# A change to a kernel

A Trainium2 kernel in raw Bass. Each change is traced through the code before it is run; then its result is given, and at the end why.

## The inputs

From the reference program:

~~~python
kernel_name = 'mk_decoder_preln_d1_seqx_r8_f0fbf6'
~~~

The reference program's inputs, by name, type and shape:

~~~text
x: float32 [4, 512, 128]
ctx_1024: float32 [4, 77, 128]
L0_attn_W_query: float32 [128, 128]
L0_attn_W_key: float32 [128, 128]
L0_attn_W_value: float32 [128, 128]
L0_xattn_fm_w: float32 [8, 8]
L0_xattn_fm_b: float32 [8]
L0_xattn_fc_w: float32 [128, 256]
L0_xattn_fc_b: float32 [128]
L0_ffn_Wqkv: float32 [6, 128, 3072]
L0_ffn_q_scale: float32 [6, 64]
L0_ffn_k_scale: float32 [6, 64]
L0_ffn_Wo: float32 [6, 1024, 128]
L0_ffn_ln_g: float32 [6, 128]
L0_ffn_ln_b: float32 [6, 128]
L0_ffn_W1: float32 [6, 128, 682]
L0_ffn_b1: float32 [6, 682]
L0_ffn_W2: float32 [6, 341, 128]
L0_ffn_b2: float32 [6, 128]
~~~

## The kernel

This version passes the check below. Parts that the changes do not touch are left out, as marked.

~~~python
from contextlib import ExitStack
import numpy as np
import concourse.bass as bass
from concourse import mybir
ALU = mybir.AluOpType
ACT = mybir.ActivationFunctionType
AX = mybir.AxisListType
F32 = mybir.dt.float32
BF16 = mybir.dt.bfloat16
I32 = mybir.dt.int32
P = 128
D = 128
BATCH, SEQ = 4, 512
GPB = SEQ // P
DEPTH = 6
NIT = DEPTH * BATCH
HEADS, DH = 16, 64
INNER = HEADS * DH
WIN = 32
PAIRS = HEADS // 2
FF = 341
FCH = [(0, 128), (128, 128), (256, FF - 256)]
CTX = 77
XH, XE, XF = 16, 8, 16
ATT_SCALE = 1.0 / float(np.sqrt(128.0))
# ... lines 26 to 32 stand in the diff
    f = np.float32
    half = np.arange(0, DH, 2, dtype=f)
    inv_freq = (f(1.0) / np.power(f(10000.0), half / f(DH))).astype(f)
    t = np.arange(SEQ, dtype=f)
    ang = (t[:, None] * inv_freq[None, :]).astype(f).astype(np.float64)
    base = ((half + f(0.4 * DH)) / f(1.4 * DH)).astype(f)
    power = ((t - SEQ // 2) / f(WIN // 2)).astype(f)
# ... lines 40 to 69 left out
def need(eng, semaphore, value):
    if isinstance(value, int) and value <= 0:
        return
    eng.wait_ge(semaphore, value)
# ... lines 74 to 81 left out
def bcast(ap, axis, n):
    u = ap.unsqueeze(axis)
    shape = list(u.shape)
    shape[axis] = n
    return u.broadcast_to(shape)
# ... lines 87 to 90 left out
        def sb(name, shape, dt=F32):
            return ctx.enter_context(nc.sbuf_tensor(name, shape, dt))
# ... lines 93 to 122 left out
def front(nc, part, a, k):
    bank, stream, skip, ident, identb, maskb, rot = (
        k[n] for n in ("bank", "stream", "skip", "ident", "identb", "maskb", "rot"))
    def sb(name, shape, dt=F32):
        return part.enter_context(nc.sbuf_tensor("front_" + name, shape, dt))
    def sem(name):
        return part.enter_context(nc.semaphore("front_" + name))
# ... lines 130 to 177 left out
    s_x, s_w, s_zero, s_bd, s_id = sem("x_in"), sem("weights_in"), sem("bd_zeroed"), sem("bd_in"), sem("ident_made")
    s_const, s_nb, s_prep, s_prepped = sem("const_ready"), sem("fmbn_ready"), sem("prep_made"), sem("prep_out")
    s_xn, s_xnT_p, s_xnT = sem("xn_ready"), sem("xnT_made"), sem("xnT_ready")
    s_qp_p, s_qp, s_va_p, s_va = sem("qp_made"), sem("qp_ready"), sem("va_made"), sem("va_ready")
    s_sc, s_nm, s_pa, s_paT_p, s_paT = sem("scores_made"), sem("max_ready"), sem("p_ready"), sem("pT_made"), sem("pT_ready")
    s_pv, s_att = sem("pv_made"), sem("att_added")
    s_cxs, s_cxT_p, s_cxT, s_zk, s_ek, s_zr, s_vx, s_kx = (
        sem(n) for n in ("cxs_ready", "cxT_made", "cxT_ready", "zk_made", "ek_ready", "zrow_ready", "vx_ready", "kx_ready"))
    s_zq, s_eq = sem("zq_made"), sem("eq_ready")
    s_xs, s_xd, s_xp, s_xm, s_xpT_p, s_xpT = (
        sem(n) for n in ("xscores_made", "xdiff_ready", "xp_ready", "xsum_ready", "xpT_made", "xpT_ready"))
    s_xav, s_xon, s_xoT_p, s_xoT, s_fc, s_xadd = (
        sem(n) for n in ("xav_made", "xon_ready", "xoT_made", "xoT_ready", "fc_made", "xatt_added"))
    s_link = sem("dve_link")
# ... lines 192 to 203 left out
    with nc.Block() as block:
        @block.sync
        def _(sp):
            for b in range(BATCH):
                sp.dma_start(stream[:, GPB * b:GPB * (b + 1), :], x_d[:, GPB * b:GPB * (b + 1), :]).then_inc(s_x, 16)
            for dst, src in consts[:7]:
                sp.dma_start(dst, src).then_inc(s_w, 16)
            sp.wait_ge(s_zero, 1)
            with nc.allow_non_contiguous_dma(reason="8 x 8 transposed blocks"):
                for h in range(XH):
                    r = slice(XE * h, XE * h + XE)
                    sp.dma_start(bd[r, r], a["L0_xattn_fm_w"].rearrange("e d -> d e")).then_inc(s_bd, 16)
        @block.gpsimd
        def _(pool):
# ... lines 218 to 226 left out
            for layer in range(DEPTH):
                for n, scl in enumerate((qscl, kscl)):
                    pool.tensor_tensor(
                        rot[:, layer, 2 * n:2 * n + 2, :].rearrange("p k (j d) -> p (k j) d", d=DH),
                        table[:, 2 * n:2 * n + 2, :].rearrange("p k (j d) -> p (k j) d", d=DH),
                        bcast(scl[:, layer, :], 1, 2 * GPB), ALU.mult).then_inc(s_const, 1)
# ... lines 233 to 336 left out
        def _(act):
            for dst, src in consts[7:]:
                act.dma_start(dst, src).then_inc(s_w, 16)
# ... lines 340 to 344 left out
            act.copy(fcT[:, :, :].rearrange("p c o -> p (c o)"), bank[0][:, 2 * P:4 * P]).then_inc(s_prepped, 1)
            act.wait_ge(s_nb, 1)
            with act.Fori(0, BATCH) as b:
                act.wait_ge(s_xnT_p, cnt(b, 2, 1))
                act.copy(xnT[:, :], bank[0][:, :]).then_inc(s_xnT, 1)
                act.wait_ge(s_qp_p, cnt(b, 1, 1))
                act.copy(qp[:, :], bank[1][:, :]).then_inc(s_qp, 1)
                act.wait_ge(s_va_p, cnt(b, 1, 1))
                act.copy(va[:, :, :].rearrange("p j d -> p (j d)"), bank[2][:, :]).then_inc(s_va, 1)
                act.copy(cxs[:, :], cx[:, b, :]).then_inc(s_cxs, 1)
                for i in range(GPB):
# ... lines 356 to 365 left out
                    act.copy(paT[:, i % 2, 0:w], tb[:, 0:w]).then_inc(s_paT, 1)
                act.wait_ge(s_cxT_p, cnt(b, 1, 1))
                act.copy(cxT[:, :], bank[2][:, 0:CTX]).then_inc(s_cxT, 1)
# ... lines 369 to 377 left out
                act.copy(xnT[:, :], bank[0][:, :]).then_inc(s_xnT, 1)
# ... lines 379 to 382 left out
                for n in range(N + 3):
# ... lines 384 to 389 left out
                    if 1 <= n < N + 1:
# ... lines 391 to 394 left out
                        act.copy(xpT[:, m % 2, :], bank[5 + m % 2][0:CTX, :]).then_inc(s_xpT, 1)
                    if n >= 3 and (n - 3) % NJ == NJ - 1:
                        g = (n - 3) // NJ
                        act.wait_ge(s_xoT_p, cnt(b, GPB, g + 1))
                        act.copy(xoT[:, :, :].rearrange("p c o -> p (c o)"), bank[1][:, 0:2 * P]).then_inc(s_xoT, 1)
        @block.vector
        def _(dve):
            links = [0]
            def link(ins, wait=True):
                links[0] += 1
                ins.then_inc(s_link, 1)
                if wait:
                    dve.wait_ge(s_link, links[0])
            dve.wait_ge(s_x, 16 * BATCH)
            dve.wait_ge(s_w, 16 * len(consts))
            with dve.Fori(0, BATCH) as b:
# ... lines 411 to 423 left out
                for i in range(GPB):
# ... lines 425 to 427 left out
                    dve.scalar_tensor_tensor(out=tile(i), in0=bank[2 * (i % 2)][:, 0:P], scalar=ainv[:, i:i + 1],
                                             in1=tile(i), op0=ALU.mult, op1=ALU.add).then_inc(s_att, 1)
# ... lines 430 to 437 left out
                dve.tensor_tensor(zrow[:, :], bank[2][0:CTX, 2 * P:3 * P], fmrow[:, :], ALU.add).then_inc(s_zr, 1)
                N = GPB * NJ
                for n in range(N + 4):
                    if n < N:
# ... lines 442 to 446 left out
                        dve.tensor_tensor(xd[:, n % 2, :].rearrange("p (h s) -> p h s", h=4), sc,
                                          bcast(xmax[:, n % 2, :], 2, CTX), ALU.subtract).then_inc(s_xd, 1)
                    if 1 <= n < N + 1:
# ... lines 450 to 452 left out
                        dve.tensor_reduce(xsum[:, g % 2, 4 * c:4 * c + 4],
                                          xp[:, m % 2, :].rearrange("p (h s) -> p h s", h=4),
                                          AX.X, ALU.add).then_inc(s_xm, 1)
                    if n >= 2 and (n - 2) % NJ == NJ - 1 and n - 2 < N:
# ... lines 457 to 462 left out
                        dve.tensor_tensor(xon[:, :, :], bank[7][:, 0:XH * XF].rearrange("p (h f) -> p h f", h=XH),
                                          bcast(xinv[:, :], 2, XF), ALU.mult).then_inc(s_xon, 1)
                    if n >= 4 and (n - 4) % NJ == NJ - 1:
                        g = (n - 4) // NJ
                        dve.wait_ge(s_fc, cnt(b, GPB, g + 1))
                        link(dve.tensor_tensor(tile(g), bank[2][:, 0:D], tile(g), ALU.add))
                        dve.tensor_tensor(tile(g), tile(g), fcb[:, :], ALU.add).then_inc(s_xadd, 1)
                dve.wait_ge(s_xadd, cnt(b, GPB, GPB))
                link(dve.tensor_copy(skip[:, bass.ds(b * GPB, GPB), :], stream[:, bass.ds(b * GPB, GPB), :]))
# ... lines 472 to 474 left out
def stack(nc, part, a, k, out):
    bank, stream, skip, ident, identb, maskb, rot = (
        k[n] for n in ("bank", "stream", "skip", "ident", "identb", "maskb", "rot"))
    def sb(name, shape, dt=F32):
# ... lines 479 to 485 stand in the diff
    w1 = sb("w1", [P, 2 * FF])
    w2 = sb("w2", [P, 3, D])
# ... lines 488 to 494 stand in the diff
    ssq = sb("ssq", [P, 2, 2 * HEADS])
    nrm = sb("nrm", [P, 2, 2 * HEADS])
    ntmp = sb("ntmp", [P, 2 * HEADS])
    qT = sb("qT", [P, PAIRS, P])
    kT = sb("kT", [P, PAIRS, WIN + SEQ])
    v_own = sb("v_own", [P, GPB, INNER])
    v_back = sb("v_back", [P, GPB, INNER])
# ... lines 502 to 509 left out
    f_x = sb("f_x", [P, GPB, D])
    f_xT = sb("f_xT", [P, SEQ + 1])
    f_n = sb("f_n", [P, GPB, D])
    f_nT = sb("f_nT", [P, SEQ])
    f_g = sb("f_g", [P, SEQ])
    f_h = sb("f_h", [P, 3, SEQ])
    st = sb("st", [P, GPB, 6])
    mv = sb("mv", [P, GPB, 2])
    lw = sb("lw", [P, 3, GPB])
    names = dict(
        zeroed="edges_zeroed", wq_in="wq_in", wk_in="wk_in", wv_in="wv_in", wo_in="wo_in", wf_in="ffn_weights_in",
        xs_r="xs_ready", xt_p="xT_made", xt_r="xT_ready", proj="proj_made", ab="cos_sin_ready", sqr="squares_ready",
# ... lines 522 to 531 stand in the diff
            self.it, self.j = it, j
        def on(self, off):
            return not isinstance(self.it, int) or 0 <= GPB * self.it + self.j + off < GPB * NIT
        def count(self, per, off, c):
            return self.it * (per * GPB) + (per * (self.j + off) + c)
        def idx(self, off):
            return (self.j + off) % GPB
        def slot(self, off):
            return (self.it * GPB + (self.j + off)) % (BATCH * GPB)
        def par(self, off):
            return (self.j + off) % 2
    def round_on(it, back):
# ... lines 544 to 550 stand in the diff
            body(it)
        with eng.Fori(2, LAST_LOOP) as it:
            body(it)
        for it in (NIT, NIT + 1):
            body(it)
    with nc.Block() as block:
        @block.sync
        def _(sp):
            def load(layer, part_no):
                w = w_d["Wqkv"][layer, :, :]
                cols = slice(INNER * part_no, INNER * (part_no + 1))
                sp.dma_start(wqkv[:, cols], w[:, cols]).then_inc(s[("wq_in", "wk_in", "wv_in")[part_no]], 16)
            def load_wo(layer):
                sp.dma_start(wo[:, :, :], w_d["Wo"][layer, :, :].rearrange("(c p) d -> p c d", p=P)).then_inc(s["wo_in"], 16)
            def load_ffn(layer):
                sp.dma_start(w1[:, :], w_d["W1"][layer, :, :]).then_inc(s["wf_in"], 16)
                w2_d = w_d["W2"][layer, :, :]
                sp.dma_start(w2[:, 0:2, :], w2_d[0:2 * P, :].rearrange("(c p) d -> p c d", p=P)).then_inc(s["wf_in"], 16)
                lo, m = FCH[2]
                sp.dma_start(w2[0:m, 2, :], w2_d[lo:lo + m, :]).then_inc(s["wf_in"], 16)
                col = lambda v, n: v.rearrange("(p o) -> p o", o=1)
                sp.dma_start(lng[:, :], col(w_d["ln_g"][layer, :], 1)).then_inc(s["wf_in"], 16)
                sp.dma_start(lnb[:, :], col(w_d["ln_b"][layer, :], 1)).then_inc(s["wf_in"], 16)
                b1 = w_d["b1"][layer, :]
                for n in range(2):
# ... lines 576 to 596 stand in the diff
        @block.tensor
        def _(pe):
            front_job = [None]
            def shared_bank(reader, value):
# ... lines 601 to 603 left out
            def transpose_x(q):
                if not q.on(1):
                    return
                shared_bank("xt_r", q.count(1, 1, 1))
                pe.wait_ge(s["xs_r"], q.count(1, 1, 1))
                pe.transpose(bank[7][:, 0:P], xs[:, q.par(1), :], ident[:, :]).then_inc(s["xt_p"], 1)
            def ffn_job(q, n):
                if not round_on(q.it, 2):
                    return
                row = q.it - 2
# ... lines 614 to 622 left out
                if n == 0:
                    pe.wait_ge(s["fx"], row + 1)
                    for c in range(GPB):
                        last = pe.transpose(b7[:, P * c:P * c + P], f_x[:, c, :], ident[:, :])
                elif n == 1:
                    pe.wait_ge(s["f1"], row + 1)
                    for c in range(GPB):
                        last = pe.transpose(b7[:, P * c:P * c + P], f_xT[:, P * c:P * c + P], ident[:, :])
                elif n == 2:
                    pe.wait_ge(s["wf_in"], weights_due(q.it, 2, DMAS_FFN))
                    pe.wait_ge(s["f3"], row + 1)
                    for c in range(GPB):
                        last = pe.transpose(b7[:, P * c:P * c + P], f_n[:, c, :], ident[:, :])
                elif n < 9:
                    c, value = (n - 3) // 2, (n - 3) % 2
                    lo, m = FCH[c]
                    if n == 3:
                        pe.wait_ge(s["f4"], row + 1)
                    col = lo if value else FF + lo
                    last = pe.matmul(b7[0:m, :], w1[:, col:col + m], f_nT[:, :], start=True, stop=True)
                else:
# ... lines 644 to 655 stand in the diff
                        need(pe, s["pT_r"], q.count(2, -4, half + 1))
                    else:
                        pe.wait_ge(s["qkT_r"], q.count(4, -2, half + 1))
                    for c in range(4):
                        pair = 4 * half + c
                        last = pe.transpose(bank[2 + half][:, P * c:P * c + P],
                                            qk_c[:, q.par(-2), kind, P * pair:P * pair + P], ident[:, :])
                    last.then_inc(s["qkT_p"], 1)
            def scores(q, half):
                b = bank[4 + half]
                if half == 0:
                    need(pe, s["av_r"], q.count(2, -4, 2))
                else:
                    need(pe, s["sub"], q.count(2, -3, 2))
# ... lines 670 to 687 left out
            def transpose_prob(q, half):
                pe.wait_ge(s["pn"], q.count(2, -3, half + 1))
                if q.on(-4):
                    pe.wait_ge(s["aT_r"], q.count(2, -4, half + 1))
                else:
                    need(pe, s["qkT_r"], q.count(4, -2, 3 + half))
# ... lines 694 to 697 left out
            def attend(q, half):
                if half == 0:
                    b = bank[6]
                    need(pe, s["av_r"], q.count(2, -4, 1))
                else:
                    b = bank[4]
                    if q.on(-2):
                        pe.wait_ge(s["sub"], q.count(2, -2, 1))
# ... lines 706 to 712 stand in the diff
                    pair = 4 * half + c
                    for w in range(4):
                        for hp in range(2):
                            half_w, wpar = w // 2, w % 2
                            r = slice(64 * half_w, 64 * half_w + 64)
                            v = (v_own if wpar else v_back)[r, j, DH * (2 * pair + hp):DH * (2 * pair + hp + 1)]
                            last = pe.matmul(b[WIN * w:WIN * w + WIN, DH * (2 * c + hp):DH * (2 * c + hp + 1)],
# ... lines 720 to 722 left out
            def transpose_att(q, half):
                pe.wait_ge(s["av_r"], q.count(2, -4, half + 1))
                if q.on(-2):
                    pe.wait_ge(s["qkT_r"], q.count(4, -2, 3 + half))
                else:
                    need(pe, s["pT_r"], q.count(2, -4, half + 1))
# ... lines 729 to 732 left out
            def out_proj(q):
                shared_bank("added", q.count(1, -4, 1))
                pe.wait_ge(s["aT_r"], q.count(2, -4, 2))
                if q.j == 0:
                    pe.wait_ge(s["wo_in"], weights_due(q.it, 1, 1))
                for c in range(PAIRS):
# ... lines 739 to 756 stand in the diff
            def body(it):
                first = Step(it, 0)
                if isinstance(it, int) and it > NIT:
                    front_job[0] = (s["added"], first.count(1, -5, 1))
                else:
                    front_job[0] = (s["xt_r"], first.count(1, 0, 1))
# ... lines 763 to 799 stand in the diff
        def _(act):
            def copy_x(q):
                if not q.on(2):
                    return
                need(act, s["xt_p"], q.count(1, 0, 1))
                act.copy(xs[:, q.par(2), :], stream[:, q.slot(2), :]).then_inc(s["xs_r"], 1)
            def shift_x(q):
# ... lines 807 to 814 stand in the diff
                kind, half = n // 2, n % 2
                act.wait_ge(s["qkT_p"], q.count(4, -2, n + 1))
                need(act, s["sc"], q.count(2, -3, 2))
                src = bank[2 + half][:, :].rearrange("p (c t) -> p c t", c=4)
                if kind == 0:
                    dst = qT[:, 4 * half:4 * half + 4, :]
                else:
                    lo = WIN + P * q.idx(-2)
                    dst = kT[:, 4 * half:4 * half + 4, lo:lo + P]
                act.copy(dst, src).then_inc(s["qkT_r"], 1)
            def store_attT(q, half):
                act.wait_ge(s["aT_p"], q.count(2, -4, half + 1))
                need(act, s["wo_p"], q.count(1, -5, 1))
                act.copy(attT[:, 4 * half:4 * half + 4, :].rearrange("p c t -> p (c t)"),
                         bank[2 + half][:, :]).then_inc(s["aT_r"], 1)
            def store_probT(q, half):
                act.wait_ge(s["pT_p"], q.count(2, -3, half + 1))
                need(act, s["av"], q.count(2, -4, 2))
                act.copy(pT[:, 4 * half:4 * half + 4, :].rearrange("p c t -> p (c t)"),
                         bank[2 + half][:, :]).then_inc(s["pT_r"], 1)
            def exponentials(q, half):
                act.wait_ge(s["sub"], q.count(2, -2, half + 1))
                need(act, s["pT_p"], q.count(2, -4, half + 1))
                act.activation(prob[:, q.par(-2), 512 * half:512 * half + 512], sdif[:, half, :],
                               ACT.Exp).then_inc(s["ex"], 1)
            def store_att(q, half):
                act.wait_ge(s["av"], q.count(2, -3, half + 1))
# ... lines 842 to 855 stand in the diff
                row = q.it - 2
                if n in (0, 1, 2, 3, 5, 7):
                    act.wait_ge(s["f_p"], row * FJOBS + (n + 1))
                if n == 0:
                    act.copy(f_xT[0:64, 0:SEQ], bank[7][0:64, :])
                    act.copy(f_xT[64:P, 1:SEQ + 1], bank[7][64:P, :]).then_inc(s["f1"], 1)
                elif n == 1:
                    act.copy(f_x[:, :, :].rearrange("p j d -> p (j d)"), bank[7][:, :]).then_inc(s["f2"], 1)
                elif n == 2:
                    act.activation(f_nT[:, :], bank[7][:, :], ACT.Identity, bias=lnb[:, 0:1],
                                   scale=lng[:, 0:1]).then_inc(s["f4"], 1)
                elif n in (3, 5, 7):
                    c = (n - 3) // 2
                    m = FCH[c][1]
                    if c > 0:
# ... lines 871 to 876 stand in the diff
                act.wait_ge(s["added"], (it - 1) * GPB)
                act.copy(f_x[:, :, :], stream[:, bass.ds(((it - 2) % BATCH) * GPB, GPB), :]).then_inc(s["fx"], 1)
            def body(it):
                copy_row(it)
# ... lines 881 to 917 stand in the diff
            rounds(act, body)
        @block.gpsimd
        def _(pool):
            def normalise(q, kind):
                pool.wait_ge(s["nr"], q.count(1, -1, 1))
                pool.wait_ge(s["rotd"], q.count(2, -1, kind + 1))
                x = qk_c[:, q.par(-1), kind, :].rearrange("p (h d) -> p h d", d=DH)
                pool.tensor_tensor(x, x, bcast(nrm[:, q.par(-1), HEADS * kind:HEADS * (kind + 1)], 2, DH),
                                   ALU.mult).then_inc(s["qkn"], 1)
            def normalise_prob(q, half):
                pool.wait_ge(s["ps"], q.count(2, -2, half + 1))
                x = prob[:, q.par(-2), 512 * half:512 * half + 512].rearrange("p (c s) -> p c s", s=64)
                pool.tensor_tensor(x, x, bcast(pinv[:, half, :], 2, 64), ALU.mult).then_inc(s["pn"], 1)
            def rotate(q, kind):
                pool.wait_ge(s["ab"], q.count(4, 0, 2 * kind + 2))
                x = qk_c[:, q.par(0), kind, :]
                pool.tensor_tensor(x, x, qk_s[:, q.par(0), kind, :], ALU.add).then_inc(s["rotd"], 1)
            def body(it):
                for j in range(GPB):
                    q = Step(it, j)
# ... lines 938 to 952 stand in the diff
            links = [0]
            def link(ins):
                links[0] += 1
                ins.then_inc(s["link"], 1)
                return links[0]
            def linked(n):
                dve.wait_ge(s["link"], n)
            norm_link = [0]
            def norm_step(q, n):
                if not q.on(-1):
                    return
                w, y = ssq[:, q.par(-1), :], nrm[:, q.par(-1), :]
                if n == 0:
                    dve.wait_ge(s["red"], q.count(4, -1, 4))
                    norm_link[0] = link(dve.tensor_scalar(w, w, 1e-24, None, ALU.max))
                    return
                linked(norm_link[0])
                if n == 1:
                    need(dve, s["qkn"], q.count(2, -3, 2))
                    norm_link[0] = link(rsqrt_guess(dve, y, w))
                    return
                ins = rsqrt_step(dve, (n - 2) % 3, y, w, ntmp[:, :])
                if n == 10:
                    ins.then_inc(s["nr"], 1)
                else:
                    norm_link[0] = link(ins)
            def score_max(q, half):
                dve.wait_ge(s["sc"], q.count(2, -2, half + 1))
                b = bank[4 + half][:, :].rearrange("p (c s) -> p c s", s=64)
                return link(dve.tensor_reduce(smax[:, half, :], b, AX.X, ALU.max))
            def score_sub(q, half, after):
                linked(after)
                need(dve, s["ex"], q.count(2, -3, half + 1))
                b = bank[4 + half][:, :].rearrange("p (c s) -> p c s", s=64)
                dve.tensor_tensor(sdif[:, half, :].rearrange("p (c s) -> p c s", s=64), b,
                                  bcast(smax[:, half, :], 2, 64), ALU.subtract).then_inc(s["sub"], 1)
            def prob_sum(q, half):
                dve.wait_ge(s["ex"], q.count(2, -2, half + 1))
                x = prob[:, q.par(-2), 512 * half:512 * half + 512].rearrange("p (c s) -> p c s", s=64)
                return link(dve.tensor_reduce(psm[:, half, :], x, AX.X, ALU.add))
            def prob_inv(q, half, after):
                linked(after)
                need(dve, s["pn"], q.count(2, -3, half + 1))
                dve.reciprocal(pinv[:, half, :], psm[:, half, :]).then_inc(s["ps"], 1)
            def add_attention(q):
                dve.wait_ge(s["wo_p"], q.count(1, -4, 1))
                x = stream[:, q.slot(-4), :]
                dve.tensor_tensor(x, bank[7][:, 0:D], x, ALU.add).then_inc(s["added"], 1)
            def cos_part(q, n):
                kind, half = n // 2, n % 2
                dve.wait_ge(s["sqr"], q.count(4, 0, n + 1))
                need(dve, s["qkT_p"], q.count(4, -2, 2 * kind + 2))
                dve.tensor_tensor(
                    qk_c[:, q.par(0), kind, 512 * half:512 * half + 512].rearrange("p (h d) -> p h d", d=DH),
                    bank[n % 2][:, :].rearrange("p (h d) -> p h d", d=DH),
                    bcast(table(q, 2 * kind), 1, 8), ALU.mult)
            def sin_part(q, n):
                kind, half = n // 2, n % 2
                b = bank[n % 2][:, :].rearrange("p (h r d) -> p h r d", r=2, d=DH // 2)
                dst = qk_s[:, q.par(0), kind, 512 * half:512 * half + 512].rearrange("p (h r d) -> p h r d", r=2, d=DH // 2)
                dve.tensor_tensor(dst[:, :, ::-1, :], b,
                                  bcast(table(q, 2 * kind + 1).rearrange("p (r d) -> p r d", r=2), 1, 8),
                                  ALU.mult).then_inc(s["ab"], 1)
            def table(q, kind):
                layer = q.it // BATCH
                lo = (layer * 4 + kind) * (GPB * DH) + q.j * DH
                flat = rot[:, :, :, :].rearrange("p l k n -> p (l k n)")
                return flat[:, lo:lo + DH] if isinstance(lo, int) else flat[:, bass.ds(lo, DH)]
            def square_sum(q, n):
                dve.wait_ge(s["sqr"], q.count(4, 0, n + 1))
                dve.tensor_reduce(ssq[:, q.par(0), 8 * n:8 * n + 8],
                                  sq[:, n % 2, :].rearrange("p (h d) -> p h d", d=DH),
                                  AX.X, ALU.add).then_inc(s["red"], 1)
            def ffn_norm(it):
# ... lines 1027 to 1029 left out
                def chain(ins, wait=True):
                    n = link(ins)
                    if wait:
                        linked(n)
                layer_norm_tiles(dve, chain, lambda j: f_x[:, j, :], st, mv, lw[:, 0, :], lw[:, 1, :], lw[:, 2, :],
                                 lambda j: f_n[:, j, :], lambda ins: ins.then_inc(s["f3"], 1))
            def ffn_job(q, n):
                if not round_on(q.it, 2):
                    return
                row = q.it - 2
                if n in (4, 6, 8):
                    c = (n - 3) // 2
                    m = FCH[c][1]
                    dve.wait_ge(s["f_p"], row * FJOBS + (n + 1))
                    dve.wait_ge(s["fg"], row * 3 + (c + 1))
                    dve.scalar_tensor_tensor(out=f_h[0:m, c, :], in0=bank[7][0:m, :], scalar=b1c[0:m, c:c + 1],
                                             in1=f_g[0:m, :], op0=ALU.add, op1=ALU.mult).then_inc(s["fh"], 1)
# ... lines 1047 to 1101 stand in the diff
            rounds(dve, body)
            dve.wait_ge(s["fadd"], NIT)
            dve.tensor_tensor(skip[:, :, :], skip[:, :, :], stream[:, :, :], ALU.add).then_inc(s["sum_r"], 1)
_INS = ['x', 'ctx_1024', 'L0_attn_W_query', 'L0_attn_W_key', 'L0_attn_W_value', 'L0_xattn_fm_w', 'L0_xattn_fm_b',
# ... lines 1106 to 1127 left out
~~~

## The check

Each version is built for the chip and then run in the instruction-level simulator with its race detector on. The run must end, and the outputs must be finite and agree with the reference within bounds. A version can fail by a data race, a semaphore race, a deadlock, NaN or inf, wrong values, a read of memory that it has not written, or a refusal by the build. The simulator fills memory that was never written with NaN and refuses most reads of bytes that still belong to an earlier tile.

## Change 1, to the kernel above

~~~diff
--- before.py
+++ after.py
@@ -26,7 +26,7 @@
 NEG = -1e30
 RSQRT_MAGIC = float(0x5F3759DF)
 LN_EPS = 1e-5
-FFN_STEPS = [[0, 1], [2, 3, 4], [5, 6, 7, 8], [9]]
+FFN_PLACES = {(0, 2): 0, (0, 3): 1, (1, 2): 2, (1, 3): 3, (1, 4): 4, (1, 5): 5, (2, 0): 6, (2, 1): 7, (2, 2): 8, (2, 3): 9}
 FJOBS = 10
 DMAS_FFN = 10
 def rotary_tables():
@@ -479,7 +479,7 @@
         return part.enter_context(nc.sbuf_tensor(name, shape, dt))
     def sem(name):
         return part.enter_context(nc.semaphore(name))
-    xT = sb("xT", [P, WIN + SEQ + 1])
+    xT = sb("xT", [P, SEQ + 1])
     xs = sb("xs", [P, 2, D])
     wqkv = sb("wqkv", [P, 3 * INNER])
     wo = sb("wo", [P, PAIRS, D])
@@ -488,7 +488,6 @@
     lng = sb("lng", [P, 1])
     lnb = sb("lnb", [P, 1])
     b1c = sb("b1c", [P, 6])
-    b2b = sb("b2b", [P, D])
     sq = sb("sq", [P, 2, 512])
     qk_c = sb("qk_c", [P, 2, 2, INNER])
     qk_s = sb("qk_s", [P, 2, 2, INNER])
@@ -522,10 +521,10 @@
         red="square_sums_ready", nr="norms_ready", rotd="rotated", qkn="qk_normed", v_r="values_ready",
         qkT_p="qkT_made", qkT_r="qkT_ready", sc="scores_made", sub="scores_read", ex="exp_ready", ps="prob_sums_ready",
         pn="prob_normed", pT_p="probT_made", pT_r="probT_ready", av="av_made", av_r="att_ready", aT_p="attT_made",
-        aT_r="attT_ready", wo_p="attn_out_made", added="attn_added", misc="shared_bank_read", fx="ffn_x_ready",
+        aT_r="attT_ready", wo_p="attn_out_made", added="attn_added", fx="ffn_x_ready",
         f_p="ffn_made", f1="ffn_shifted_ready", f2="ffn_shiftedT_ready", f3="ffn_normed", f4="ffn_normedT_ready",
-        fg="ffn_gate_ready", fh="ffn_hidden_ready", fadd="ffn_added", link="dve_chain", flink="dve_ffn_chain",
-        sum_r="out_summed", stored="out_stored", adp="att_add_done")
+        fg="ffn_gate_ready", fh="ffn_hidden_ready", fadd="ffn_added", link="dve_chain",
+        sum_r="out_summed", shift="values_shifted", stored="out_stored")
     s = {key: sem(name) for key, name in names.items()}
     class Step:
         def __init__(self, it, j):
@@ -544,7 +543,11 @@
         return not isinstance(it, int) or 0 <= it - back < NIT
     def weights_due(it, back, dmas):
         return ((it - back) // BATCH + 1) * (16 * dmas)
+    def values_shifted(q, off):
+        row, j = (q.j + off) // GPB, (q.j + off) % GPB
+        return (q.it + row) * (16 * (2 * GPB - 1)) + 16 * (1 + 2 * j)
     w_d = {n: a["L0_ffn_" + n] for n in ("Wqkv", "Wo", "ln_g", "ln_b", "W1", "b1", "W2", "b2")}
+    NPROJ = 6
     LAST_LOOP = NIT
     def rounds(eng, body):
         for it in (0, 1):
@@ -576,21 +579,35 @@
                     sp.dma_start(b1c[:, 3 * n:3 * n + 2],
                                  b1[FF * n:FF * n + 2 * P].rearrange("(c p) -> p c", p=P)).then_inc(s["wf_in"], 16)
                     sp.dma_start(b1c[0:m, 3 * n + 2:3 * n + 3], col(b1[FF * n + lo:FF * n + lo + m], 1)).then_inc(s["wf_in"], 16)
-                sp.dma_start(b2b[:, :], w_d["b2"][layer:layer + 1, :].broadcast_to([P, D])).then_inc(s["wf_in"], 16)
+                sp.dma_start(w2[m:m + 1, 2, :], w_d["b2"][layer:layer + 1, :]).then_inc(s["wf_in"], 16)
             with nc.allow_non_contiguous_dma(reason="bias columns"):
                 for n in range(3):
                     load(0, n)
                 load_wo(0)
                 load_ffn(0)
+                def shift_values(it, j):
+                    q = Step(it, j)
+                    sp.wait_ge(s["v_r"], q.count(2, 0, 2))
+                    if j > 0:
+                        sp.dma_start(v_back[0:WIN, j, :], v_own[P - WIN:P, j - 1, :]).then_inc(s["shift"], 16)
+                    sp.dma_start(v_back[WIN:P, j, :], v_own[0:P - WIN, j, :]).then_inc(s["shift"], 16)
+                def layer_rows(layer):
+                    g = BATCH * GPB * layer
+                    for row in range(BATCH):
+                        for j in range(GPB):
+                            shift_values(BATCH * layer + row, j)
+                            if layer > 0 and row == 1 and j == 0:
+                                sp.wait_ge(s["wo_p"], g)
+                                load_wo(layer)
+                            if layer > 0 and row == 2 and j == 0:
+                                sp.wait_ge(s["fadd"], BATCH * layer)
+                                load_ffn(layer)
+                layer_rows(0)
                 for layer in range(1, DEPTH):
-                    g = BATCH * GPB * layer
                     for n in range(3):
-                        sp.wait_ge(s["proj"], 8 * (g - 1) + (2, 4, 8)[n])
+                        sp.wait_ge(s["proj"], NPROJ * (BATCH * GPB * layer - 1) + 2 * n + 2)
                         load(layer, n)
-                    sp.wait_ge(s["wo_p"], g)
-                    load_wo(layer)
-                    sp.wait_ge(s["fadd"], BATCH * layer)
-                    load_ffn(layer)
+                    layer_rows(layer)
             sp.wait_ge(s["sum_r"], 1)
             sp.dma_start(out.rearrange("b (j p) d -> p (b j) d", p=P), skip[:, :, :]).then_inc(s["stored"], 16)
             sp.wait_ge(s["stored"], 16)
@@ -644,12 +661,15 @@
                     pe.wait_ge(s["fh"], row * 3 + 3)
                     for t in range(GPB):
                         for c, (lo, m) in enumerate(FCH):
+                            m += c == 2
                             last = pe.matmul(b7[:, P * t:P * t + P], f_h[0:m, c, P * t:P * t + P], w2[0:m, c, :],
                                              start=(c == 0), stop=(c == 2))
                 last.then_inc(s["f_p"], 1)
-            def transpose_qk(q):
-                for n in range(4):
-                    kind, half = n // 2, n % 2
+            def ffn_place(q, place):
+                if (q.j, place) in FFN_PLACES:
+                    ffn_job(q, FFN_PLACES[q.j, place])
+            def transpose_qk(q, kind):
+                for half in range(2):
                     if half == 0:
                         pe.wait_ge(s["qkn"], q.count(2, -2, kind + 1))
                     if kind == 0:
@@ -706,7 +726,8 @@
                     else:
                         pe.wait_ge(s["av_r"], q.count(2, -4, 2))
                 pe.wait_ge(s["pT_r"], q.count(2, -3, half + 1))
-                pe.wait_ge(s["v_r"], q.count(4, -3, 3 + half))
+                pe.wait_ge(s["v_r"], q.count(2, -3, half + 1))
+                pe.wait_ge(s["shift"], values_shifted(q, -3))
                 pe.nop(nofuse=True)
                 j = q.idx(-3)
                 for c in range(4):
@@ -739,18 +760,16 @@
                     last = pe.matmul(bank[7][:, 0:D], attT[:, c, :], wo[:, c, :], start=(c == 0), stop=(c == PAIRS - 1))
                 last.then_inc(s["wo_p"], 1)
             def project(q, n):
-                part_no = min(n // 2, 2)
-                if q.j == 0 and n % 2 == 0 and n < 6:
+                part_no = n // 2
+                if q.j == 0 and n % 2 == 0:
                     pe.wait_ge(s[("wq_in", "wk_in", "wv_in")[part_no]], weights_due(q.it, 0, 1))
                 if n < 2:
                     if n == 0:
                         pe.wait_ge(s["xt_r"], q.count(1, 0, 1))
-                    need(pe, s["v_r"], q.count(4, -1, 3 + n))
-                elif n < 6:
+                    need(pe, s["v_r"], q.count(2, -1, 1 + n))
+                else:
                     pe.wait_ge(s["ab"], q.count(4, 0, n - 1))
-                else:
-                    pe.wait_ge(s["v_r"], q.count(4, 0, n - 5))
-                lo = P * q.j + (0 if n >= 6 else WIN)
+                lo = P * q.j
                 col = INNER * part_no + 512 * (n % 2)
                 pe.matmul(bank[n % 2][:, :], xT[:, lo:lo + P], wqkv[:, col:col + 512],
                           start=True, stop=True).then_inc(s["proj"], 1)
@@ -763,37 +782,44 @@
                 for j in range(GPB):
                     q = Step(it, j)
                     if q.on(-2):
-                        transpose_qk(q)
-                    ffn_job(q, FFN_STEPS[j][0])
+                        transpose_qk(q, 0)
+                    ffn_place(q, 0)
+                    if q.on(0):
+                        project(q, 0)
+                        project(q, 1)
+                    ffn_place(q, 1)
+                    if q.on(-2):
+                        transpose_qk(q, 1)
+                    ffn_place(q, 2)
+                    if q.on(0):
+                        project(q, 2)
+                    if q.on(-2):
+                        scores(q, 0)
+                    if q.on(0):
+                        project(q, 3)
+                    if q.on(-2):
+                        scores(q, 1)
                     if q.on(-4):
                         transpose_att(q, 0)
                         transpose_att(q, 1)
-                    if q.on(-2):
-                        scores(q, 0)
-                        scores(q, 1)
-                    if q.on(-4):
-                        out_proj(q)
+                    transpose_x(q)
+                    if q.on(0):
+                        project(q, 4)
                     if q.on(-3):
                         transpose_prob(q, 0)
                         transpose_prob(q, 1)
-                    if len(FFN_STEPS[j]) > 1:
-                        ffn_job(q, FFN_STEPS[j][1])
+                    if q.on(0):
+                        project(q, 5)
+                    if q.on(-4):
+                        out_proj(q)
+                    ffn_place(q, 3)
                     if q.on(-3):
                         attend(q, 0)
-                    transpose_x(q)
-                    if q.on(0):
-                        for n in range(4):
-                            project(q, n)
-                    if len(FFN_STEPS[j]) > 2:
-                        ffn_job(q, FFN_STEPS[j][2])
+                    ffn_place(q, 4)
                     if q.on(-3):
                         attend(q, 1)
-                    if q.on(0):
-                        for n in range(4, 8):
-                            project(q, n)
-                    if len(FFN_STEPS[j]) > 3:
-                        ffn_job(q, FFN_STEPS[j][3])
-            pe.wait_ge(s["zeroed"], 3)
+                    ffn_place(q, 5)
+            pe.wait_ge(s["zeroed"], 5)
             transpose_x(Step(0, -1))
             rounds(pe, body)
         @block.scalar
@@ -807,8 +833,8 @@
                 if not q.on(1):
                     return
                 act.wait_ge(s["xt_p"], q.count(1, 1, 1))
-                need(act, s["proj"], q.count(8, -2, 8))
-                lo = WIN + P * q.idx(1)
+                need(act, s["proj"], q.count(NPROJ, -2, NPROJ))
+                lo = P * q.idx(1)
                 act.copy(xT[0:64, lo:lo + P], bank[7][0:64, 0:P])
                 act.copy(xT[64:P, lo + 1:lo + 1 + P], bank[7][64:P, 0:P]).then_inc(s["xt_r"], 1)
             def store_qkT(q, n):
@@ -842,14 +868,14 @@
                 need(act, s["aT_p"], q.count(2, -4, half + 1))
                 act.copy(att[:, 512 * half:512 * half + 512], bank[6 if half == 0 else 4][:, :]).then_inc(s["av_r"], 1)
             def squares(q, n):
-                act.wait_ge(s["proj"], q.count(8, 0, n + 1))
+                act.wait_ge(s["proj"], q.count(NPROJ, 0, n + 1))
                 need(act, s["red"], q.count(4, 0, n - 1))
                 act.activation(sq[:, n % 2, :], bank[n % 2][:, :], ACT.Square).then_inc(s["sqr"], 1)
             def store_values(q, n):
-                act.wait_ge(s["proj"], q.count(8, 0, 5 + n))
+                act.wait_ge(s["proj"], q.count(NPROJ, 0, 5 + n))
                 need(act, s["av"], q.count(2, -4, 2))
-                dst = v_own if n < 2 else v_back
-                act.copy(dst[:, q.idx(0), 512 * (n % 2):512 * (n % 2) + 512], bank[n % 2][:, :]).then_inc(s["v_r"], 1)
+                need(act, s["shift"], values_shifted(q, -3))
+                act.copy(v_own[:, q.idx(0), 512 * n:512 * n + 512], bank[n % 2][:, :]).then_inc(s["v_r"], 1)
             def ffn_job(q, n):
                 if not round_on(q.it, 2):
                     return
@@ -871,6 +897,9 @@
                         act.wait_ge(s["fh"], row * 3 + c)
                     act.activation(f_g[0:m, :], bank[7][0:m, :], ACT.Gelu,
                                    bias=b1c[0:m, 3 + c:4 + c]).then_inc(s["fg"], 1)
+            def ffn_place(q, place):
+                if (q.j, place) in FFN_PLACES:
+                    ffn_job(q, FFN_PLACES[q.j, place])
             def copy_row(it):
                 if not round_on(it, 2):
                     return
@@ -881,37 +910,44 @@
                 for j in range(GPB):
                     q = Step(it, j)
                     if q.on(-2):
-                        for n in range(4):
-                            store_qkT(q, n)
-                    ffn_job(q, FFN_STEPS[j][0])
+                        store_qkT(q, 0)
+                        store_qkT(q, 1)
+                    ffn_place(q, 0)
+                    if q.on(0):
+                        squares(q, 0)
+                        squares(q, 1)
+                    ffn_place(q, 1)
+                    if q.on(-2):
+                        store_qkT(q, 2)
+                        store_qkT(q, 3)
+                    ffn_place(q, 2)
+                    if q.on(0):
+                        squares(q, 2)
+                        squares(q, 3)
                     if q.on(-4):
                         store_attT(q, 0)
                         store_attT(q, 1)
+                    shift_x(q)
+                    if q.on(0):
+                        store_values(q, 0)
                     if q.on(-3):
                         store_probT(q, 0)
                         store_probT(q, 1)
                     if q.on(-2):
                         exponentials(q, 0)
+                    if q.on(0):
+                        store_values(q, 1)
+                    if q.on(-2):
                         exponentials(q, 1)
-                    if len(FFN_STEPS[j]) > 1:
-                        ffn_job(q, FFN_STEPS[j][1])
+                    ffn_place(q, 3)
                     if q.on(-3):
                         store_att(q, 0)
-                    shift_x(q)
-                    if q.on(0):
-                        for n in range(4):
-                            squares(q, n)
-                    if len(FFN_STEPS[j]) > 2:
-                        ffn_job(q, FFN_STEPS[j][2])
+                    ffn_place(q, 4)
                     if q.on(-3):
                         store_att(q, 1)
-                    if q.on(0):
-                        for n in range(4):
-                            store_values(q, n)
-                    if len(FFN_STEPS[j]) > 3:
-                        ffn_job(q, FFN_STEPS[j][3])
+                    ffn_place(q, 5)
                     copy_x(q)
-            act.wait_ge(s["zeroed"], 3)
+            act.wait_ge(s["zeroed"], 5)
             copy_x(Step(0, -2))
             copy_x(Step(0, -1))
             shift_x(Step(0, -1))
@@ -938,15 +974,17 @@
                     if q.on(-1):
                         normalise(q, 0)
                         normalise(q, 1)
-                    if q.on(-2):
-                        normalise_prob(q, 0)
-                        normalise_prob(q, 1)
                     if q.on(0):
                         rotate(q, 0)
                         rotate(q, 1)
-            pool.memset(xT[:, 0:WIN + 1], 0.0).then_inc(s["zeroed"], 1)
+                    if q.on(-2):
+                        normalise_prob(q, 0)
+                        normalise_prob(q, 1)
+            pool.memset(xT[:, 0:1], 0.0).then_inc(s["zeroed"], 1)
             pool.memset(kT[:, :, 0:WIN], 0.0).then_inc(s["zeroed"], 1)
             pool.memset(f_xT[:, 0:1], 0.0).then_inc(s["zeroed"], 1)
+            pool.memset(v_back[0:WIN, 0, :], 0.0).then_inc(s["zeroed"], 1)
+            pool.memset(f_h[:, 2, :], 1.0).then_inc(s["zeroed"], 1)
             rounds(pool, body)
         @block.vector
         def _(dve):
@@ -1047,55 +1085,54 @@
                 elif n == 9:
                     dve.wait_ge(s["f_p"], row * FJOBS + (n + 1))
                     x = stream[:, bass.ds((row % BATCH) * GPB, GPB), :]
-                    linked(link(dve.tensor_tensor(x, bank[7][:, :].rearrange("p (j d) -> p j d", d=D), x, ALU.add)))
-                    dve.tensor_tensor(x, x, bcast(b2b[:, :], 1, GPB), ALU.add).then_inc(s["fadd"], 1)
+                    dve.tensor_tensor(x, bank[7][:, :].rearrange("p (j d) -> p j d", d=D), x, ALU.add).then_inc(s["fadd"], 1)
+            def ffn_place(q, place):
+                if (q.j, place) in FFN_PLACES:
+                    ffn_job(q, FFN_PLACES[q.j, place])
             def body(it):
                 links[0] = 0
                 for j in range(GPB):
                     q = Step(it, j)
                     norm_step(q, 0)
-                    ffn_job(q, FFN_STEPS[j][0])
                     norm_step(q, 1)
-                    if q.on(-2):
-                        m0 = score_max(q, 0)
-                        norm_step(q, 2)
-                        score_sub(q, 0, m0)
-                        norm_step(q, 3)
-                        m1 = score_max(q, 1)
-                        norm_step(q, 4)
-                        score_sub(q, 1, m1)
-                    else:
-                        for n in range(2, 5):
-                            norm_step(q, n)
-                    norm_step(q, 5)
-                    if q.on(-4):
-                        add_attention(q)
-                    norm_step(q, 6)
-                    if len(FFN_STEPS[j]) > 1:
-                        ffn_job(q, FFN_STEPS[j][1])
-                    norm_step(q, 7)
-                    if q.on(-2):
-                        p0 = prob_sum(q, 0)
-                        norm_step(q, 8)
-                        p1 = prob_sum(q, 1)
-                        norm_step(q, 9)
-                        prob_inv(q, 0, p0)
-                        norm_step(q, 10)
-                        prob_inv(q, 1, p1)
-                    else:
-                        for n in range(8, 11):
-                            norm_step(q, n)
+                    ffn_place(q, 0)
+                    for n in range(2):
+                        if q.on(0):
+                            cos_part(q, n)
+                        norm_step(q, 2 + 3 * n)
+                        if q.on(0):
+                            sin_part(q, n)
+                        norm_step(q, 3 + 3 * n)
+                        if q.on(0):
+                            square_sum(q, n)
+                        norm_step(q, 4 + 3 * n)
+                    ffn_place(q, 1)
+                    for n in range(8, 11):
+                        norm_step(q, n)
+                    ffn_place(q, 2)
                     if q.on(0):
-                        for n in range(4):
+                        for n in range(2, 4):
                             cos_part(q, n)
                             sin_part(q, n)
                             square_sum(q, n)
-                    if len(FFN_STEPS[j]) > 2:
-                        ffn_job(q, FFN_STEPS[j][2])
+                    if q.on(-2):
+                        m0 = score_max(q, 0)
+                        score_sub(q, 0, m0)
+                        m1 = score_max(q, 1)
+                        score_sub(q, 1, m1)
+                        p0 = prob_sum(q, 0)
+                    if q.on(-4):
+                        add_attention(q)
+                    if q.on(-2):
+                        prob_inv(q, 0, p0)
+                    ffn_place(q, 3)
+                    if q.on(-2):
+                        p1 = prob_sum(q, 1)
+                        prob_inv(q, 1, p1)
+                    ffn_place(q, 4)
+                    ffn_place(q, 5)
                     if j == 0:
                         ffn_norm(it)
-                    if len(FFN_STEPS[j]) > 3:
-                        ffn_job(q, FFN_STEPS[j][3])
                 if links[0]:
                     linked(links[0])
                     dve.sem_inc(s["link"], -links[0])
~~~

### Trace

1. The hunks in order.
 - `FFN_STEPS` becomes `FFN_PLACES`; ten jobs on bank 7 move.
 - `xT` loses its WIN columns and `b2b` goes.
 - Semaphore `shift` is new; `misc`, `flink` and `adp` go. `values_shifted` and `NPROJ = 6` are new.
 - SP: b2 goes to `w2[85:86, 2, :]`. SBUF-to-SBUF copies `v_own` to `v_back` are new, and the weight loads move between them.
 - PE: the third FFN chunk contracts 86 rows. `transpose_qk` is split by kind, `attend` waits on `shift`, there are six projections, and the order is new.
 - ACT: `xT` offsets, proj and v_r counts, a `shift` wait and a new order.
 - Pool: `normalise_prob` goes last; two memsets are added.
 - DVE: the bias add goes; new order.

2. Columns of `xT`. `shift_x` writes `lo = P * q.idx(1)`, with the upper half at lo+1 to lo+128. For tile 3 that ends at column 512 of 513. Column lo+128 was last read by the projections of tile q-2, and `need(act, s["proj"], q.count(NPROJ, -2, NPROJ))` covers them. The upper half of column 0 stays zero from the memset. Closed.

3. Meaning of `v_back`. It must hold the values 32 tokens earlier. Rows 32 to 127 come from `v_own[0:96, j]`, and rows 0 to 31 from `v_own[96:128, j-1]`. For j = 0 the old zero `xT` columns gave zero values, and `memset(v_back[0:WIN, 0, :], 0.0)` gives the same. No copy touches those bytes, and PE waits `zeroed` at 5, the number of memsets. Closed.

4. Counts of `shift`. A row has 1 + 2*3 = 7 copies, 112. After tile j the total is 112*it + 16*(1+2j).
 - `values_shifted(q, -3)` at it=0, j=2 is -112+112 = 0, which `need` skips. At it=0, j=3 it is 16.
 - At it=2, j=0 it is 112+48 = 160, row 1 through tile 1. That is tile q-3.
 - At it=24, j=2 it is 23*112+112 = 2688, the total.

5. Reuse of `v_own` and `v_back`. `store_values(q)` overwrites tile q-4. Its last matmul reader is `attend` in step q-1, awaited through `av` at `count(2, -4, 2)`. Its last copy reader is the edge copy of tile q-3, awaited through `shift`. The SP copy for tile q follows `v_r` of q, which follows both waits, so `v_back` is free as well. Closed for data, provided the `shift` threshold means what it counts.

6. Does that threshold mean it? SP issues the copies of tile q-2 once `v_r` allows, without waiting for those of q-3. Increments of q-2 may therefore be in flight while `attend(q, 0)` waits for q-3. The Trainium skill's DMA page warns that two DMAs in flight on one semaphore can fill each other's count, and that completion is not FIFO per issuing engine. On silicon this is a real exposure. All increments come from one issuing queue, each as `then_inc(.., 16)`, and roughly a whole step of six projections lies between tiles. Whether the race detector orders completions of one queue is not shown by the code. This stays open as the main risk.

7. Bank 7 order. Step j=3 now ends with `transpose_x` and then `out_proj`, while `body` still starts with `front_job = (xt_r, first.count(1, 0, 1))`. Can job 0 overwrite `out_proj` output that DVE has not read?
 - At it=2 the first user is job 0, place (0, 2), which waits `s["fx"]` at row+1. `copy_row` raises `fx` after `added >= (it - 1) * GPB` = 4. The needed count is `first.count(1, -5, 1)` = 8-5+1 = 4, the same number.
 - In general both are 4it-4.
 - At it=1 no `out_proj` precedes.
 The `fx` wait closes it.

8. The constant 97. At it=24 `first.count(1, 0, 1)` is 97 with 96 tiles. `on` returns True for a loop register, so at it=23, j=3 the loop transposes a 97th tile and `shift_x` raises `xt_r` to 97. No hang.

9. Banks 0 and 1. Projections 4 and 5 are released by `v_r` 1 and 2; `need(pe, s["v_r"], q.count(2, -1, 1 + n))` matches. Projections 2 to 5 wait `ab` at n-1, the reading of part n-2, which is the same bank. `cos_part` waits `sqr`, so ACT has read too. Closed.

10. Banks 2 and 3 go kind 0, kind 1, attention, probability, as before. Kind 0 waits `pT_r`, kind 1 waits `qkT_r`, and the ACT copies follow the same order. `cos_part` for n=2,3 needs four `qkT_p`, and PE makes kind 1 before `project(q, 2)`. Closed.

11. Cycles at FFN places, j=2.
 - PE job 6 precedes projection 0, and DVE job 6 precedes `cos_part(q, 0)`.
 - PE job 7 needs `fh` of job 6; ACT job 7 follows squares 1.
 - PE and DVE job 8 both precede part 2.
 - Job 9 follows `out_proj` on PE and `add_attention` on DVE.
 At j=1, DVE job 4 at place 4 follows `prob_inv(q, 1)`, which needs ACT exponentials issued before ACT place 3 and Pool's `pn` of tile q-3, from an earlier step. No cycle appears.

12. SP weight loads. For layer 1, `load_wo` follows `v_r` of tile 20 and `wo_p >= 16`, reached in step 19. PE in step 20 issues projection 5 before `out_proj`, which waits for the new `wo`; so tile 20's values can be stored and SP proceeds. `load_ffn` follows tile 24 and `fadd >= 4`, reached in row 5; job 2 needs it at row 6, j=1. The final q, k, v loads wait 6*15+2, 4, 6. No cycle.

13. FFN bias. Row 85 of `f_h[:, 2, :]` keeps 1.0, since DVE writes only rows 0 to 84. `w2` row 85 holds b2, loaded as the tenth DMA of `wf_in`, so `DMAS_FFN = 10` holds. `fadd` now rises on the only add.

14. DVE chain. Norm steps are 2,3,4 then 5,6,7 then 8,9,10, each behind `linked(norm_link[0])`. `score_sub` and `prob_inv` take their own link values. Pool's `rotate` before `normalise_prob` waits only on `ab`, made before the scores. `qkn` for tile q-3 is from an earlier step. Closed.

15. Weighing. Values, capacity, bank reuse and progress all close. The riskiest new access is the PE read of `v_back` in `attend`, closed by `pe.wait_ge(s["shift"], values_shifted(q, -3))` as far as completions of one queue count in order. If the detector refuses that, the failure is a semaphore race. The forecast is a pass, with that as the chief reserve.

Verdict before the run: it passes the check (chance of passing: 63 in 100).

### Result

The version failed with a semaphore race.

~~~text
SemaphoreRace: Activation (I-4516) waits for semaphore $189 values_shifted >= 16, which can be met by SP (I-1163) (incremented it to 16) and also by SP (I-1169) (incremented it to 80): on hardware the wait may pass after either.
~~~

## Trying a fix

Step 6 found this. Activation's wait for 16 in `store_values` counts tile 0's copy, I-1163; tile 2's second copy, I-1169, brings 16 + 32 + 32 = 80 and may be in flight too. SP must see all earlier copies landed before issuing another tile's.

~~~diff
--- before.py
+++ after.py
@@ -589,4 +589,5 @@
                     q = Step(it, j)
                     sp.wait_ge(s["v_r"], q.count(2, 0, 2))
+                    need(sp, s["shift"], values_shifted(q, -1))
                     if j > 0:
                         sp.dma_start(v_back[0:WIN, j, :], v_own[P - WIN:P, j - 1, :]).then_inc(s["shift"], 16)
~~~

The new wait is 0 for tile 0, hence skipped, then 16, 48, 80, 112: exactly the copies already issued. Every later increment is therefore ordered after those that Activation's and PE's waits count, which all fall on tile boundaries. The copies awaited need nothing further from SP, so no cycle arises. The reserve is a second fault hidden so far, most likely in the new bank 7 order, whose helper is partly left out. Chance of passing: 82 in 100.

The patched version passed the check.

The run confirms that the added SP wait removes the reported race and that no hidden fault, in bank 7 or elsewhere, fails this check. It proves nothing about a chip. The patch cures the fault, though the copies touch different bytes and need no order by data. "SP must see all earlier copies landed" is too strong: a semaphore per slot would also serve. The totals identify the message's instructions: only SP's copies raise `shift`, in this run in program order, so 16 is tile 0's copy and 80 is tile 2's second. On Activation only `store_values` waits on it.

## Why change 1 failed

Here an increment of `shift` that a wait does not count must follow that wait or the increments it counts. Before the change no DMA was involved: ACT wrote `v_back` itself and raised `v_r` in order. The Trainium skill's DMA page says later completions can fill a count. On a chip (not run), `attend` could read unfinished `v_back`, and later `store_values` could overwrite `v_own` under a copy; at ACT's first wait no earlier data is at stake.

The trace in hindsight. Step 6 reached the cause and cited the right page, and step 15 named a semaphore race as the failure to expect, but the suspicion was left open. Step 6 leaned on one queue's increments and on "roughly a whole step of six projections lies between tiles". Time is no order, and the page it cited denies FIFO completion.

Step 6 also named only tile q-2 as in flight. At ACT's wait tile q-1 is possible too, which is why the message says 80 and not 48. It looked only at `attend`, while the message names an Activation wait, the one in `store_values` that step 5 had used. Listing SP's totals 16, 48, 80 beside a wait for 16, with no SP wait on `shift`, would have settled it. Step 15 wrongly called the access closed "as far as completions of one queue count in order".

Step 12 calls the loads at 6*15+2, 4, 6 "final"; they are the first reloads, for layer 1.

To carry over. When a change adds DMAs that share a semaphore, list the totals that can be in flight at each wait. A threshold below the largest total that can be issued before the wait is a race, unless the increments beyond it follow those that the threshold counts (for instance because the issuer waits in between for them), or each in-flight slot has its own semaphore.
